# A change to a kernel

A Trainium2 kernel in raw Bass. Each change is traced through the code before it is run; then its result is given, and at the end why.

## The inputs

From the reference program:

~~~python
kernel_name = 'mk_cond_seq_d1_seqx_r2_a3c5b6'
~~~

The reference program's inputs, by name, type and shape:

~~~text
x: float32 [2, 2048, 576]
cond_1152: float32 [2, 576]
L0_cond_w_mod: float32 [576, 3456]
L0_cond_b_mod: float32 [3456]
L0_cond_w_qkv: float32 [576, 1728]
L0_cond_b_qkv: float32 [1728]
L0_cond_g_q: float32 [36]
L0_cond_g_k: float32 [36]
L0_cond_w_proj: float32 [576, 576]
L0_cond_b_proj: float32 [576]
L0_cond_w1: float32 [576, 2304]
L0_cond_b1: float32 [2304]
L0_cond_w2: float32 [2304, 576]
L0_cond_b2: float32 [576]
~~~

## The kernel

This version passes the check below. Parts that the changes do not touch are left out, as marked.

~~~python
import concourse.bass as bass
import numpy as np
from concourse import mybir
# ... lines 4 to 12 stand in the diff
AX = mybir.AxisListType
B, N, H = 2, 2048, 576
NH = 16
HD = H // NH
MLP = 4 * H
EPS = 1e-6
P = 128
KF = H // P
KT = H - KF * P
KC = KF + 1
CH = 512
TPC = CH // P
NCH = N // CH
NT = N // P
GH = 4
# ... lines 28 to 37 stand in the diff
HALF = H // 2
WS = 64.0
STEPS = NT // 2
UNITS = GH * NCH
LAG = 3
# ... lines 43 to 49 stand in the diff
    shape[axis] = n
    return v.broadcast_to(shape)
class Start:
    AHEAD = 2
    SLICED = KC + 1
    COLS = 3 * GW
    def __init__(self, nc, ctx, keep, place, ps, wq, xhi, x, c, w_mod, b_mod, w_qkv, b_qkv, g_q, g_k, b2, gates_dram):
        sb = lambda n, s, d, at: place("st_" + n, s, d, at)
        sem = lambda n: ctx.enter_context(nc.semaphore("st_" + n))
        self.nc, self.keep, self.ps, self.wq = nc, keep, ps, wq
        self.c, self.w_mod, self.b_mod, self.w_qkv, self.b_qkv = c, w_mod, b_mod, w_qkv, b_qkv
        self.g_q, self.g_k, self.b2, self.gates_dram = g_q, g_k, b2, gates_dram
# ... lines 62 to 79 stand in the diff
        self.lone_mean = sb("lone_mean", [P, 8], F32, 211072)
        self.c_loaded, self.small_loaded, self.b2_loaded = sem("c_loaded"), sem("small_loaded"), sem("b2_loaded")
        self.zeroed, self.exp_ready, self.silu_step, self.silu_ready = sem("zeroed"), sem("silu_exp"), sem("silu_step"), sem("silu_ready")
        self.gain_step, self.ident_zero, self.ident_done = sem("gain_step"), sem("ident_zero"), sem("ident_done")
# ... lines 84 to 88 left out
        self.blank, self.mean_ready, self.centred, self.high, self.low = sem("blank"), sem("mean"), sem("centred"), sem("high"), sem("low")
        self.ones_ready, self.stk_ready = sem("ones"), sem("stk_ready")
# ... lines 91 to 122 left out
        rows = self.gates_dram.rearrange("(b v n) -> b v n", b=B, v=3)
        for v, q, part in ((0, 0, 0), (1, 96, 0), (2, 96, 1)):
# ... lines 125 to 134 left out
        for p0, k, src in ((0, KF, tail), (KT, KF, tail), (0, KC, tail), (KT, KC, bias)):
# ... lines 136 to 139 left out
        part = lambda i, p0, p1: self.word[n][i][p0:p1, :].rearrange("p (t n) -> p t n", t=3)
        for k in range(KF):
            sp.dma_start(part(k, 0, P), self.of_group(self.w_qkv[k * P:(k + 1) * P, :], g)).then_inc(self.w_loaded, 16)
        for p0, i, src in ((0, KF, tail), (KT, KF, tail), (0, KC, tail), (KT, KC, bias)):
# ... lines 144 to 147 left out
        nc, sT, cT, eT, rT = self.nc, self.sT, self.cT, self.eT, self.rT
# ... lines 149 to 159 left out
        nc, keep, gain2, bound = self.nc, self.keep, self.gain2, self.bound
# ... lines 161 to 172 left out
        tiles = ([self.wm_first[:, k, :] for k in range(KC)],
                 [self.wm_low[:, k, :] for k in range(3)] + [self.wm_mid[:, :], self.wm_tail[:, :]])[s]
# ... lines 175 to 186 left out
        n, rows = 32 * (2, 4)[s], self.rows[s]
# ... lines 188 to 202 left out
        for v, add in ((0, 0.0), (1, 1.0)):
# ... lines 204 to 215 left out
        nc, mean = self.nc, self.mean[g]
# ... lines 217 to 238 left out
        st, cols, wq = self.stage[g], self.group_cols(g), self.wq
# ... lines 240 to 242 left out
        st, cols, wq = self.stage[g], self.group_cols(g), self.wq
# ... lines 244 to 246 left out
    def slice_at(self, G, u, late=0):
# ... lines 248 to 262 left out
        cols, word, wq = self.group_cols(self.AHEAD + n), self.word[n][i], self.wq
# ... lines 264 to 275 left out
        cols, word, wq = self.group_cols(self.AHEAD + n), self.word[n][i], self.wq
# ... lines 277 to 284 left out
def split_products(xhi, xlo, w, tokens, cols, bias=True):
    for k in range(KF):
        yield xhi[:, k, tokens], w[:, k, cols]
        yield xhi[:, k, tokens], w[:, KF + k, cols]
        yield xlo[:, k, tokens], w[:, k, cols]
    yield xhi[:, KF, tokens], w[:, 8, cols]
    if bias:
        yield xlo[0:97, KF, tokens], w[0:97, 9, cols]
    else:
        yield xlo[:, KF, tokens], w[:, 8, cols]
def attention_mlp(nc, keep, place, x, c, w_mod, b_mod, w_qkv, b_qkv, g_q, g_k, b2, sums_dram, den_dram, rden_dram, mods_dram, out, halves,
                  w_proj, b_proj, w1, b1, w2, gates_dram):
    with ExitStack() as ctx:
        sem = lambda n: ctx.enter_context(nc.semaphore("at_" + n))
        xf = x.rearrange("b n h -> (b n) h")
        GROUPS = B * NG
# ... lines 301 to 308 left out
        PARTS = ((0, 0, 4, 2, 0), (1, 0, 4, 4, 1), (2, 0, 2, 5, 2), (2, 2, 4, 6, 3), (3, 0, 1, 7, 4), (3, 1, 2, 8, 4), (3, 2, 3, 9, 5), (3, 3, 4, 10, 5))
        RAWS, STORED = 10, (4, 4, 2, 2, 2, 2)
        sb = lambda n, s, d, at: place("at_" + n, s, d, at)
        wq = sb("wq", [P, 10, 3 * H], F16, 0)
# ... lines 313 to 331 stand in the diff
        nmv = sb("nmv", [P, NT, 2], F32, 209664)
        nrstd = sb("nrstd", [P, 2, NT], F32, 209792)
        tssq = sb("tssq", [P, 2, QK], F32, 209920)
        diag = sb("diag", [P, P], F16, 209984)
        nmax = sb("nmax", [P, 1], F32, 210240)
        mv = sb("mv", [P, TPC, 2], F32, 210272)
        rstd = sb("rstd", [P, 2, TPC], F32, 210304)
# ... lines 339 to 345 stand in the diff
        acc = ps[:, 4:6, :].rearrange("p a n -> p (a n)")
        row_bank = lambda G: ps[:, 7 if G else 5, :]
        tile_pair = ps[:, 6:8, :].rearrange("p a n -> p (a n)")
        def tile_bank(X, c0, c1):
            return tile_pair[:, bass.ds((X % 2) * CH + c0, c1 - c0)]
        x_loaded = [sem("x_loaded0"), sem("x_loaded1")]
        stats_ready, mv_ready, var_ready, rstd_ready, y_ready = sem("stats"), sem("mv"), sem("var"), sem("rstd"), sem("y")
        xt_ready, aff_ready, xhi_ready, xlo_ready = sem("xt"), sem("aff"), sem("xhi"), sem("xlo")
        qkv_ready, raw_ready = sem("qkv"), sem("raw")
# ... lines 355 to 362 stand in the diff
        n_rows, n_hole, n_scaled, n_hat, n_hi, n_lo, n_turned = (
            sem("n_" + n) for n in ("rows", "hole", "scaled", "hat", "hi", "lo", "turned"))
        w_loaded, w_high, w_low, w_stored = sem("w_loaded"), sem("w_high"), sem("w_low"), sem("w_stored")
        SLICED = NG
        SLICES = Mlp.SLICES
        word = xy[:, 0:H].rearrange("p (a n) -> p a n", a=2)
        word_hi, word_lo = wq[:, 0:2, 0:HALF], wq[:, 2:4, 0:HALF]
# ... lines 370 to 378 stand in the diff
        hat_hi, hat_lo = ([t[:, e, HOLE:N] for t in hole] for e in range(2))
        hat_rows = [[t[:, e:e + 2, at:at + HALF] for t, e, at in zip(hole_later, es, (HOLE // 2, c, HOLE // 2))] for es, c in (((2, 4, 2), 0), ((4, 4, 4), HALF))]
# ... lines 381 to 393 left out
        def _(sp):
# ... lines 395 to 399 left out
            def turn_heads(m):
                t, i0, i1, _, n = PARTS[m]
# ... lines 402 to 426 left out
            for stored, tiles in zip(tq_stored, STORED):
                sp.wait_ge(stored, 16 * tiles)
            def store_sums(G, u):
                U = G * UNITS + u
# ... lines 431 to 439 stand in the diff
                sp.wait_ge(n_mv, r + 1)
                sp.dma_start(xy[:, 0:H], xf[N + r * P:N + r * P + P, :]).then_inc(n_loaded, 16)
# ... lines 442 to 444 left out
            def unit(G, u):
                U = G * UNITS + u
# ... lines 447 to 483 left out
                if 0 <= i < SLICES:
                    src, half, r0, cols = slices[i]
# ... lines 486 to 506 left out
            store_sums(GROUPS - 1, UNITS - 1)
            sp.wait_ge(oT_stored, OS * (GROUPS * UNITS + OT))
# ... lines 509 to 534 stand in the diff
                    pool.tensor_tensor(tssq[:, 1, :], tssq[:, 0, :], keep.head_eps[:, 0:QK], ALU.add).then_inc(t_msq, 1)
                pool.wait_ge(t_msq, X + 1)
                pool.tensor_tensor(tssq[:, 1, :], tssq[:, 1, :], keep.power[:, 0:QK], ALU.pow).then_inc(t_rstd, 1)
# ... lines 538 to 542 left out
            def power(m):
                t, i0, i1 = PARTS[m][0:3]
# ... lines 545 to 564 left out
            for k in range(KC):
                pool.wait_ge(aff_ready, k + 1)
                pool.tensor_copy(xhi[:, k, 0:CH], aff[:, k % 2, :]).then_inc(xhi_ready, 1)
                if k == 1:
# ... lines 569 to 589 stand in the diff
                    pool.wait_ge(n_mv, NT + 1)
                    pool.tensor_tensor(nrstd[:, 0, :], nmv[:, :, 1], keep.eps[:, 0:1].broadcast_to([P, NT]), ALU.add).then_inc(n_var, 1)
                    pool.wait_ge(n_var, 1)
                    pool.tensor_tensor(nrstd[:, 1, :], nrstd[:, 0, :], keep.power[:, 0:NT], ALU.pow).then_inc(n_rstd, 1)
                if (G in HAT_GROUPS and u == 0) or (G == HATS_IN and u == LATE_FROM):
# ... lines 595 to 598 left out
                    pool.tensor_scalar(scale_row[n], scale_row[n], 1.0, None, ALU.add).then_inc(n_hole, 1)
                if U + 1 < TILES:
                    tile_power(U + 1)
                if start.slice_at(G, u):
# ... lines 603 to 610 stand in the diff
            def tile_high(X):
                act.wait_ge(t_yg, X + 1)
                act.wait_ge(t_stored, 16 * X + 16)
                act.copy(tstk[:, :, 1:1 + HD], txc[:, :, :]).then_inc(t_high, 1)
            def tile_high_again():
                act.copy(tstk[:, 0:GH, 1 + 2 * HD:SW], txc[:, 0:GH, :])
# ... lines 617 to 632 stand in the diff
                act.copy(hat_hi[n][:, 0:H], xy[:, 0:H])
                act.copy(hat_hi[n][:, H:KC * P], xy[:, KF * P:H]).then_inc(n_hi, 1)
# ... lines 635 to 638 left out
            def unit(G, u, sliced=False):
                U = G * UNITS + u
                at_end = isinstance(u, int) and u == UNITS - 1
                first = isinstance(u, int) and U == 0
                X = U + 1
                tail, fresh = G < GROUPS - 1, G < GROUPS - 2 or (G == GROUPS - 2 and not at_end)
# ... lines 645 to 652 stand in the diff
                    elif s == 0:
                        act.wait_ge(start.gates_stored, 16 * 3 * B)
                    act.activation(p[:, s % NP, :], ps[:, 2 * (s % 2):2 * (s % 2) + 2, :].rearrange("p a n -> p (a n)"),
                                   ACT.Exp).then_inc(exp_done, 1)
                    if tail and s == 1:
# ... lines 658 to 664 stand in the diff
                    if hat_in(G, u):
# ... lines 666 to 688 left out
            def raw(n):
                t, i0, i1 = (n // 2, 2 * (n % 2), 2 * (n % 2) + 2) if n < RAWS - TPC else (NCH - 1, n - RAWS + TPC, n - RAWS + TPC + 1)
                act.wait_ge(qkv_ready, n + 1)
                if t >= 2 and i0 == 0:
# ... lines 693 to 700 stand in the diff
                if m:
                    act.wait_ge(ssq_ready, m)
                act.activation(sq[:, i0:i1, :], xc[:, t % 2, i0:i1, :, :].rearrange("p i e d -> p i (e d)"), ACT.Square).then_inc(sq_ready, 1)
            def high(m):
                t, i0, i1 = PARTS[m][0:3]
# ... lines 706 to 710 left out
                part, heads = stk[:, t % 2, i0:i1, :, :], xc[:, t % 2, i0:i1, :, :]
# ... lines 712 to 773 left out
            for G in range(GROUPS):
# ... lines 775 to 791 left out
                else:
                    with act.Fori(0, sliced) as u:
                        unit(G, u, True)
# ... lines 795 to 801 stand in the diff
            def tile_sum(X):
                dve.wait_ge(t_sq, X + 1)
                nc.vector.tensor_reduce(tssq[:, 0, :], txc[:, :, :], AX.X, ALU.add).then_inc(t_ssq, 1)
                if isinstance(X, int) and X in EPS_BY_POOL:
# ... lines 806 to 814 left out
            def tile_low(X):
                dve.wait_ge(t_high, 2 * X + 2)
                for e, at in ((0, 1 + HD), (GH, 1 + 2 * HD)):
                    last = nc.vector.tensor_tensor(tstk[:, e:e + GH, at:at + HD], txc[:, e:e + GH, :], tstk[:, e:e + GH, 1:1 + HD], ALU.subtract)
                last.then_inc(t_low, 1)
# ... lines 820 to 825 stand in the diff
                    return 2 * (u - half)
                if isinstance(u, int) and s in (0, 1) and half < G * UNITS + u <= UNITS:
                    return 2 * (G * UNITS + u - half) - 1
# ... lines 829 to 843 left out
            def unit(G, u, sliced=False):
                U = G * UNITS + u
                at_end = isinstance(u, int) and u == UNITS - 1
                first = isinstance(u, int) and U == 0
                X = U + 1
                tail, fresh = G < GROUPS - 1, G < GROUPS - 2 or (G == GROUPS - 2 and not at_end)
# ... lines 850 to 857 stand in the diff
                        tile_low(U)
# ... lines 859 to 1024 left out
            for G in range(GROUPS):
# ... lines 1026 to 1044 left out
                else:
                    with dve.Fori(0, sliced) as u:
                        unit(G, u, True)
# ... lines 1048 to 1053 stand in the diff
            def scores(G, U, h, qc, s):
# ... lines 1055 to 1090 stand in the diff
                    n = t * KC + k
# ... lines 1092 to 1098 left out
            def product(t, i):
# ... lines 1100 to 1103 left out
                t0 = (t * TPC + i) * P
                ops = list(split_products(xhi, xlo, wq, slice(t0, t0 + P), slice(None)))
# ... lines 1106 to 1155 left out
            pe.wait_ge(start.cols_ready, 2)
            tile_products(0, 0, 1, range(0, 14))
# ... lines 1158 to 1192 stand in the diff
                    with pe.Fori(0, GH * NT) as n:
                        g, h, i = G * GH * NT + n, n // NT, n % NT
                        if G == 0:
                            pe.wait_ge(raw_ready, RAWS)
# ... lines 1197 to 1207 left out
                        last.then_inc(g_scores, 1)
                        pe.wait_ge(g_diag, g + 1)
# ... lines 1210 to 1226 stand in the diff
    while f < end:
        h, d = f // HD, f % HD
        heads = (end - f) // HD if d == 0 else 0
        width = heads * HD if heads else min(HD - d, end - f)
# ... lines 1231 to 1237 stand in the diff
    CHUNKS = B * NCH
# ... lines 1239 to 1253 stand in the diff
        sb = lambda n, s, d, at: place("ml_" + n, s, d, at)
        sem = lambda n: ctx.enter_context(nc.semaphore("ml_" + n))
        self.nc, self.keep, self.ps, self.ends = nc, keep, ps, ends
        self.xf = x.rearrange("b n h -> (b n) h")
        self.outf = out.rearrange("b n h -> (b n) h")
        self.sums_dram, self.den_dram, self.rden_dram, self.gates_dram = sums_dram, den_dram, rden_dram, gates_dram
# ... lines 1260 to 1262 left out
        self.ohi = sb("ohi", [P, KC, CH], F16, 52992)
        self.olo = sb("olo", [P, KC, CH], F16, 58112)
        held = sb("held", [P, 2 * 3 * CH], F32, 63232)
        self.tok = held[:, 0:TPC * KC * P].rearrange("p (i n) -> p i n", i=TPC)
        self.slot = held[:, :].rearrange("p (s v n) -> p s v n", s=2, v=3)
        self.xhi = sb("xhi", [P, KC, CH], F16, 75520)
        self.xlo = sb("xlo", [P, KC, CH], F16, 80640)
        self.aff = sb("aff", [P, 2, CH], F32, 85760)
        self.gates = sb("gates", [P, B, 3, H], F32, 89856)
        self.part = sb("part", [P, 2, H], F32, 103680)
# ... lines 1273 to 1279 left out
        self.mv = sb("mv", [P, TPC, 2], F32, 209344)
        self.rstd = sb("rstd", [P, 2, TPC], F32, 209376)
# ... lines 1282 to 1288 stand in the diff
        self.xt_ready, self.aff_ready, self.xhi_ready, self.xlo_ready = (
            sem("xt"), sem("aff"), sem("xhi"), sem("xlo"))
        self.up_ready, self.gelu_done, self.hhi_ready, self.hlo_ready, self.out_ready = (
            sem("up"), sem("gelu"), sem("hhi"), sem("hlo"), sem("outr"))
        self.gates_loaded, self.b1_loaded = sem("gates_loaded"), sem("b1_loaded")
        self.blank, self.wp_loaded, self.w1_loaded, self.w2_loaded = sem("blank"), sem("wp_loaded"), sem("w1_loaded"), sem("w2_loaded")
# ... lines 1295 to 1301 stand in the diff
    def total(self, k):
        return self.slot[:, k % 2, 0, :]
# ... lines 1304 to 1317 left out
    def load_sums(self, sp, J, ks):
        for k in ks:
            rows = P if k < KF else KT
            loaded = self.held_loaded[k % 2]
# ... lines 1322 to 1330 stand in the diff
    def load_x(self, sp, J):
        sp.wait_ge(self.stored, 16 * J if J else 16)
        sp.dma_start(self.x1[:, (J % 2) * TPC:(J % 2 + 1) * TPC, :],
                     self.xf[J * CH:(J + 1) * CH, :].rearrange("(i p) n -> p i n", p=P)).then_inc(self.x_loaded, 16)
    def load_wp(self, sp):
        wp, rows = self.wp, lambda half, r0, r1: self.halves.wp[half, r0:r1, :]
        for half in range(2):
# ... lines 1338 to 1341 left out
        for half, row in ((0, 64), (1, 96)):
            sp.dma_start(wp[row:row + 1, 9, :], rows(half, H, H + 1)).then_inc(self.wp_loaded, 16)
    def load_w1(self, sp):
        w1, rows = self.w1, lambda half, r0, r1: self.halves.w1[half, r0:r1, :]
        for half in range(2):
            sp.dma_start(w1[:, half * KF:(half + 1) * KF, :], rows(half, 0, KF * P).rearrange("(k p) n -> p k n", p=P)).then_inc(self.w1_loaded, 16)
            for odd in range(2):
                side = (half + odd) % 2
# ... lines 1350 to 1352 left out
        for half in range(2):
# ... lines 1354 to 1359 left out
    def sync_early(self, sp, u):
        ends = self.ends
        if u == 0:
            sp.wait_ge(ends.t_mm, self.TILES)
            sp.wait_ge(ends.t_stored, 16 * self.TILES + 16)
            sp.wait_ge(ends.scores_ready, (self.UNITS_DONE - UNITS) * STEPS)
            sp.wait_ge(self.rden_stored, 16)
# ... lines 1367 to 1373 stand in the diff
                sp.dma_start(self.b1col[:, :], self.b1.rearrange("(f p) -> p f", p=P)).then_inc(self.b1_loaded, 16)
# ... lines 1375 to 1389 left out
        for J in range(self.CHUNKS - 1):
# ... lines 1391 to 1399 left out
        last = self.CHUNKS - 1
# ... lines 1401 to 1416 left out
        for J in range(self.CHUNKS):
# ... lines 1418 to 1449 left out
    def scalar(self, act):
        def gelu(J, f):
# ... lines 1452 to 1454 left out
            act.activation(self.g32[:, f % 2, :], self.up_bank(f), ACT.Gelu_apprx_tanh, bias=self.b1col[:, f:f + 1],
                           scale=1.0 / WS).then_inc(self.gelu_done, 1)
        act.wait_ge(self.b1_loaded, 16)
        for J in range(self.CHUNKS):
            more = J + 1 < self.CHUNKS
            for f in range(FT):
                gelu(J, f)
                if more and f in self.HIGH_AT:
                    self.high_o(act, J + 1, self.HIGH_AT[f])
# ... lines 1464 to 1474 stand in the diff
        dve.wait_ge(self.ohi_ready, J * KC + k + 1)
        self.nc.vector.tensor_tensor(self.olo[0:rows, k, :], self.total(k)[0:rows, :], self.ohi[0:rows, k, :], ALU.subtract).then_inc(self.olo_ready, 1)
# ... lines 1477 to 1479 left out
    def vector_early(self, dve, u, s):
        if u == 0 and s == 2:
# ... lines 1482 to 1489 stand in the diff
            self.low_o(dve, 0, self.LOW_IN[u])
# ... lines 1491 to 1496 left out
        if u in self.NORMAL_IN:
# ... lines 1498 to 1508 left out
            if s == 5:
                dve.wait_ge(self.first_rstd, i + 1)
                row = self.x1[:, i, :]
# ... lines 1512 to 1522 left out
        gate = self.gates[:, b, v, :].rearrange("p (h n) -> p h n", h=2)
        self.nc.vector.tensor_tensor(self.part[:, i % 2, :].rearrange("p (h n) -> p h n", h=2), pair, gate, ALU.mult).then_inc(self.pair_taken, 1)
    def add_part(self, dve, J, i, r, after):
        row = self.x1[:, (J % 2) * TPC + i, :]
# ... lines 1527 to 1531 left out
    def vector(self, dve):
        nc, keep = self.nc, self.keep
# ... lines 1534 to 1582 left out
        for J in range(self.CHUNKS):
            more = J + 1 < self.CHUNKS
            for f in range(FT):
                if J == 0 and f == FT - 1:
                    dve.wait_ge(self.rden_stored, 16 * B)
# ... lines 1588 to 1596 stand in the diff
                project(J + 1, TPC + 2 * TPC * J)
            down(J, (2 * TPC if more else TPC) + 2 * TPC * J, more)
# ... lines 1599 to 1606 left out
    def tensor_early(self, pe, u, s):
        if u in self.PROJECT_IN and self.PROJECT_AT[s]:
            i, (n0, n1) = self.PROJECT_IN[u], self.PROJECT_AT[s]
            ops = list(split_products(self.ohi, self.olo, self.wp, slice(i * P, (i + 1) * P), slice(0, H)))
# ... lines 1611 to 1628 left out
    def tensor(self, pe):
        nc, keep, ends = self.nc, self.keep, self.ends
        def by_token(i, r, ops, awaited=None):
# ... lines 1632 to 1700 left out
        for J in range(self.CHUNKS):
            more = J + 1 < self.CHUNKS
# ... lines 1703 to 1706 left out
class Keep:
    def __init__(self, ctx, nc):
        sb = lambda n, s, d: ctx.enter_context(nc.sbuf_tensor(n, s, d))
# ... lines 1710 to 1712 left out
        self.eps = sb("eps", [P, TPC], F32)
        self.head_eps = sb("head_eps", [P, TPC * QK], F32)
        self.gate = sb("gate", [P, 28], F32)
        self.ones16 = sb("ones16", [P, 1], F16)
        self.gain = sb("gain", [P, HD], F32)
# ... lines 1718 to 1724 stand in the diff
    halves = Halves(nc.dram_tensor("w_proj_halves", (2, H + 1, H), F16, kind="Internal").ap(),
                    nc.dram_tensor("w1_halves", (2, H, MLP), F16, kind="Internal").ap(),
                    nc.dram_tensor("w2_halves", (2, MLP, H), F16, kind="Internal").ap())
    with ExitStack() as ctx:
        keep = Keep(ctx, nc)
        def place(name, shape, dtype, at):
            with ExitStack() as one:
                if at:
                    one.enter_context(nc.sbuf_tensor(name + "_below", [P, at // 4], F32))
                return one.enter_context(nc.sbuf_tensor(name, shape, dtype))
# ... lines 1735 to 1738 left out
def kernel(**inputs):
# ... lines 1740 to 1750 left out
    gates_dram = nc.dram_tensor("gates_row", (B * 3 * H,), F32, kind="Internal").ap()
    dit_block(nc, *args, out, o_dram, gates_dram)
    return _run(nc, [arrays], core_ids=[0]).results[0]["out_0"]
~~~

## The check

Each version is built for the chip and then run in the instruction-level simulator with its race detector on. The run must end, and the outputs must be finite and agree with the reference within bounds. A version can fail by a data race, a semaphore race, a deadlock, NaN or inf, wrong values, a read of memory that it has not written, or a refusal by the build. The simulator fills memory that was never written with NaN and refuses most reads of bytes that still belong to an earlier tile.

## Change 1, to the kernel above

~~~diff
--- before.py
+++ after.py
@@ -4,9 +4,7 @@
 from collections import namedtuple
 from contextlib import ExitStack
 F32 = mybir.dt.float32
-F32R = mybir.dt.float32r
 F16 = mybir.dt.float16
-BF16 = mybir.dt.bfloat16
 I32 = mybir.dt.int32
 ALU = mybir.AluOpType
 ACT = mybir.ActivationFunctionType
@@ -28,10 +26,8 @@
 NG = NH // GH
 GW = GH * HD
 QK = 2 * GH
-VW = 2 * HD + 1
-VP = VW + 1
 RW = HD + 1
-RP = RW + 1
+HP = P // 2
 SW = 3 * HD + 1
 SP = 112
 FT = MLP // P
@@ -43,7 +39,7 @@
 NP = 4
 SAFE = 64.0
 OT = 2
-OS = 3 * 16
+OS = 2 * 16
 def bcast(ap, axis, n):
     v = ap.unsqueeze(axis)
     shape = list(v.shape)
@@ -62,18 +58,18 @@
         self.wm_first = sb("wm_first", [P, KC, 2 * H], F32, 75520)
         self.wm_low = sb("wm_low", [P, 3, 4 * H], F32, 75520)
         self.wm_mid = sb("wm_mid", [P, 4 * H], F32, 117504)
-        self.wm_tail = sb("wm_tail", [P, 4 * H], F32, 126720)
+        self.wm_tail = sb("wm_tail", [P, 4 * H], F32, 127232)
         self.rows = (sb("rows_first", [P, KC * P], F32, 103168), sb("rows_rest", [P, KC * P], F32, 207104))
         self.gate_rows = sb("gate_rows", [P, 2, H], F32, 159488)
         self.b2_rows = sb("b2_rows", [P, H], F32, 164096)
-        self.sT = sb("sT", [P, KC, 32], F32, 156928)
-        self.cT, self.eT, self.rT = (sb(n, [P, KC, B], F32, 157568 + 64 * i) for i, n in enumerate(("cT", "eT", "rT")))
-        self.gain2 = sb("gain2", [P, 2, HD], F32, 157760)
-        self.bound = sb("bound", [P, 2], F32, 158080)
-        self.mean = [sb(f"mean{g}", [P, self.SLICED * 8], F32, 158144 + 192 * g) for g in range(self.AHEAD)]
-        self.stage = [sb(f"stage{g}", [P, self.SLICED, self.COLS], F32, (126720, 192256)[g]) for g in range(self.AHEAD)]
+        self.sT = sb("sT", [P, KC, 32], F32, 157440)
+        self.cT, self.eT, self.rT = (sb(n, [P, KC, B], F32, 158080 + 64 * i) for i, n in enumerate(("cT", "eT", "rT")))
+        self.gain2 = sb("gain2", [P, 2, HD], F32, 158272)
+        self.bound = sb("bound", [P, 2], F32, 158592)
+        self.mean = [sb(f"mean{g}", [P, self.SLICED * 8], F32, 158656 + 192 * g) for g in range(self.AHEAD)]
+        self.stage = [sb(f"stage{g}", [P, self.SLICED, self.COLS], F32, (127232, 192256)[g]) for g in range(self.AHEAD)]
         self.tails, self.bias_hi = xhi[:, 0, N - CH:N - CH + self.COLS], xhi[:, 1, N - CH:N - CH + self.COLS]
-        later = self.later = [sb(f"later{g}", [P, QK, N // 2], F32, at) for g, at in ((2, 126720), (3, 75520))]
+        later = self.later = [sb(f"later{g}", [P, QK, N // 2], F32, at) for g, at in ((2, 127232), (3, 75520))]
         self.word = [[t[:, i, N // 4:N // 4 + self.COLS] for i in range(self.SLICED)] for t in later]
         self.word_hi = [t[:, QK - 1, N // 4:N // 4 + self.COLS // 2].bitcast(F16) for t in later]
         self.lone = sb("lone", [P, 8], F32, 211040)
@@ -313,19 +309,17 @@
         xhi = sb("xhi", [P, KC, N], F16, 34560)
         xlo = sb("xlo", [P, KC, N], F16, 55040)
         qk_even = sb("qk_even", [P, QK, N], F16, 75520)
-        v32 = sb("v32", [P, 2 * NT, GH, HD], F32, 108288)
-        qk_odd = sb("qk_odd", [P, QK, N], F16, 126720)
-        stk = sb("stk", [P, 2, TPC, QK, P], F16, 126720)
-        sq = sb("sq", [P, TPC, 2 * GW], F32, 143104)
-        xc = sb("xc", [P, 2, TPC, QK, HD], F32, 147712)
-        p = sb("p", [P, NP, 2 * CH], F32, 159488)
-        plo = sb("plo", [P, NP, 2 * CH], F32R, 175872)
+        v32 = sb("v32", [P, 2 * NT, GH, RW], F32, 108288)
+        qk_odd = sb("qk_odd", [P, QK, N], F16, 127232)
+        stk = sb("stk", [P, 2, TPC, QK, P], F16, 127232)
+        sq = sb("sq", [P, TPC, 2 * GW], F32, 143616)
+        xc = sb("xc", [P, 2, TPC, QK, HD], F32, 148224)
+        p = sb("p", [P, NP, 2 * CH], F32, 160000)
         xin = sb("xin", [P, 2 * TPC, H], F32, 159488)
         y = sb("y", [P, TPC, KC * P], F32, 177920)
         aff = sb("aff", [P, 2, CH], F32, 188160)
-        v16 = sb("v16", [P, 2, NT, VP], F16, 192256)
-        vr = sb("vr", [P, 2, NT, RP], F32R, 196992)
-        oT = sb("oT", [VW, CH], F32, 201856)
+        half = sb("half", [RW, CH], F32, 196992)
+        oT = sb("oT", [RW, CH], F32, 201856)
         tstk = sb("tstk", [P, QK, P], F16, 203904)
         txc = sb("txc", [P, QK, HD], F32, 205952)
         xy = sb("xy", [P, KC * P], F32, 207104)
@@ -339,7 +333,6 @@
         ssq = sb("ssq", [P, 2, 2, TPC * QK], F32, 210336)
         stats = sb("stats", [P, TPC, 2, 6], F32, 210848)
         nstats = stats[:, 0, :, :]
-        pgate = keep.gate[:, 16:20]
         qkT = (qk_even, qk_odd)
         ps = ctx.enter_context(nc.psum_tensor("at_ps", [P, 8, 512], F32))
         mm_bank = lambda i: ps[:, i, :]
@@ -355,8 +348,8 @@
         sq_ready, ssq_ready, msq_ready, hrstd_ready = sem("sq"), sem("ssq"), sem("msq"), sem("hrstd")
         yn_ready, yg_ready, high_ready, low_ready = sem("yn"), sem("yg"), sem("high"), sem("low")
         tq_stored = [sem(f"tq_stored{n}") for n in range(len(STORED))]
-        scores_ready, exp_done, plo_ready, pv_done = sem("scores"), sem("exp"), sem("plo"), sem("pv")
-        oT_ready, oT_stored = sem("oT"), sem("oT_stored")
+        scores_ready, exp_done, pv_done = sem("scores"), sem("exp"), sem("pv")
+        half_ready, oT_ready, oT_stored = sem("half"), sem("oT"), sem("oT_stored")
         t_mm, t_sq, t_ssq, t_msq, t_rstd, t_yn, t_yg, t_high, t_low, t_stored = (
             sem("t_" + n) for n in ("mm", "sq", "ssq", "msq", "rstd", "yn", "yg", "high", "low", "stored"))
         n_loaded, n_stats, n_mv, n_var, n_rstd = (sem("n_" + n) for n in ("loaded", "stats", "mv", "var", "rstd"))
@@ -370,9 +363,8 @@
         slices = ([(w_proj[k * P:min((k + 1) * P, H), :], halves.wp, k * P, slice(0, H)) for k in range(KC)] + [(b_proj.unsqueeze(0), halves.wp, H, slice(0, H))] +
                   [(w1[k * P:min((k + 1) * P, H), c0:c0 + H], halves.w1, k * P, slice(c0, c0 + H)) for c0 in range(0, MLP, H) for k in range(KC)] +
                   [(w2[f * P:(f + 1) * P, :], halves.w2, f * P, slice(0, H)) for f in range(FT)])
-        vh_ready, head_ready, first_head = sem("vh"), sem("head"), sem("first_head")
         g_scores, g_max, g_diag, g_row, g_done = sem("g_scores"), sem("g_max"), sem("g_diag"), sem("g_row"), sem("g_done")
-        ends = Ends(t_mm, t_yn, t_stored, scores_ready, head_ready, pv_done, exp_done, oT_ready, oT_stored)
+        ends = Ends(t_mm, t_yn, t_stored, scores_ready, pv_done, exp_done, oT_ready, oT_stored)
         start = Start(nc, ctx, keep, place, ps, wq, xhi, x, c, w_mod, b_mod, w_qkv, b_qkv, g_q, g_k, b2, gates_dram)
         rest = Mlp(nc, ctx, keep, place, ps, ends, x, sums_dram, den_dram, rden_dram, out, halves, b1, gates_dram)
         hole, hole_later = [qkT[(HATS_IN + 1) % 2], qkT[HATS_IN % 2], qkT[HATS_IN % 2]], [start.later[HATS_IN % 2], start.later[1 - HATS_IN % 2], start.later[1 - HATS_IN % 2]]
@@ -431,9 +423,8 @@
                 C, h = (G // NG) * NCH + u % NCH, (G % NG) * GH + u // NCH
                 sp.wait_ge(oT_ready, U + 1 + OT)
                 sp.wait_ge(oT_stored, OS * (U + OT))
-                for part, p0 in ((0, 0), (1, RW)):
-                    sp.dma_start(sums_dram[part, bass.ds(C, 1), bass.ds(h * HD, HD), :].rearrange("c d t -> (c d) t"),
-                                 oT[p0:p0 + HD, :]).then_inc(oT_stored, 16)
+                sp.dma_start(sums_dram[bass.ds(C, 1), bass.ds(h * HD, HD), :].rearrange("c d t -> (c d) t"),
+                             oT[0:HD, :]).then_inc(oT_stored, 16)
                 sp.dma_start(den_dram[bass.ds(C, 1), bass.ds(h, 1), :].rearrange("c h t -> (c h) t"),
                              oT[HD:RW, :]).then_inc(oT_stored, 16)
             def load_row(r):
@@ -509,26 +500,6 @@
             rest.sync(sp)
         @block.gpsimd
         def _(pool):
-            gate = lambda n: pool.tensor_tensor(pgate[:, n:n + 1], keep.eps[:, 0:1], keep.eps[:, 0:1], ALU.add)
-            def head(Hh):
-                part, h = (Hh // GH) % 2, Hh % GH
-                v = v32[:, part * NT:(part + 1) * NT, h, :]
-                pool.wait_ge(pv_done, max(Hh - 1, 0) * NCH * STEPS + 1)
-                gate(0)
-                pool.tensor_copy(vr[:, Hh % 2, :, 0:HD], v)
-                pool.tensor_copy(v16[:, Hh % 2, :, 0:HD], v).then_inc(vh_ready, 1)
-                pool.wait_ge(vh_ready, Hh)
-                gate(1)
-                pool.tensor_tensor(v16[:, Hh % 2, :, RW:VW], v, v16[:, Hh % 2, :, 0:HD], ALU.subtract).then_inc(head_ready, 1)
-            def head_of(n, t0, t1):
-                v, tiles = v32[:, t0:t1, 0, :], slice(t0, t1)
-                pool.wait_ge(raw_ready, RAWS if t1 == NT else 2 * t1 // TPC)
-                gate(2)
-                pool.tensor_copy(vr[:, 0, tiles, 0:HD], v)
-                pool.tensor_copy(v16[:, 0, tiles, 0:HD], v).then_inc(first_head, 1)
-                pool.wait_ge(first_head, 2 * n + 1)
-                gate(1)
-                pool.tensor_tensor(v16[:, 0, tiles, RW:VW], v, v16[:, 0, tiles, 0:HD], ALU.subtract).then_inc(first_head, 1)
             def tile_power(X):
                 if X in EPS_BY_POOL:
                     pool.wait_ge(t_ssq, X + 1)
@@ -569,21 +540,17 @@
                     rstd_of(1)
             rstd_of(2)
             power(0)
-            pool.wait_ge(start.low, 2)
-            pool.memset(v16[:, :, :, HD:HD + 1], 1.0)
-            pool.memset(vr[:, :, :, HD:HD + 1].bitcast(F32), 1.0).then_inc(start.ones_ready, 1)
             rstd_of(3)
             pool.wait_ge(start.rows_ready, 2)
             for a in range(2):
                 pool.memset(stk[:, a, :, 0:GH, 0:1], 0.0)
                 pool.memset(stk[:, a, :, GH:QK, 0:1], 1.0)
                 pool.memset(stk[:, a, :, :, SW:P], 0.0).then_inc(start.stk_ready, 1)
+            pool.memset(v32[:, :, :, HD:RW], 1.0).then_inc(start.ones_ready, 1)
             power(1)
-            head_of(0, 0, NT // 2)
             for m in range(2, len(PARTS)):
                 power(m)
             tile_power(0)
-            head_of(1, NT // 2, NT)
             for U in range(GROUPS * UNITS):
                 G, u = U // UNITS, U % UNITS
                 if U == RSTD_IN * UNITS:
@@ -603,8 +570,6 @@
                     start.centre_word(pool, *start.slice_at(G, u))
                 if G == GROUPS - 1:
                     rest.gpsimd_early(pool, u)
-                if u % NCH == 2 and U // NCH + 1 < B * NH:
-                    head(U // NCH + 1)
             rest.gpsimd(pool)
         @block.scalar
         def _(act):
@@ -617,16 +582,12 @@
                 act.copy(tstk[:, GH:QK, 1 + HD:1 + 2 * HD], txc[:, GH:QK, :]).then_inc(t_high, 1)
             def tile_v(X, row):
                 act.wait_ge(t_mm, X + 1)
-                act.activation(v32[:, bass.ds(row, 1), :, :].rearrange("p a h d -> p (a h d)"), tile_bank(X, 2 * GW, 3 * GW),
+                act.activation(v32[:, bass.ds(row, 1), :, 0:HD].rearrange("p a h d -> p (a h) d"), tile_bank(X, 2 * GW, 3 * GW).rearrange("p (h d) -> p h d", d=HD),
                                ACT.Copy, scale=1.0 / WS)
             def tile_square(X):
                 act.wait_ge(t_low, X + 1)
                 act.wait_ge(t_high, 2 * X + 1)
                 act.activation(txc[:, :, :].rearrange("p e d -> p (e d)"), tile_bank(X, 0, 2 * GW), ACT.Square).then_inc(t_sq, 1)
-            def keep_oT(U):
-                act.wait_ge(pv_done, U * STEPS + 1)
-                act.wait_ge(oT_stored, (U + 1) * OS)
-                act.copy(oT[:, :], acc[0:VW, bass.ds(((U + 1) % 2) * CH, CH)]).then_inc(oT_ready, 1)
             def hat_high(n, r):
                 act.wait_ge(n_hat, r + 1)
                 act.wait_ge(n_turned, 32 * r + 32)
@@ -645,8 +606,6 @@
                 row = (G % 2) * NT if at_end else ((G + 1) % 2) * NT + u + 1
                 for s in range(STEPS):
                     n = U * STEPS + s
-                    if s == LAG and not first:
-                        keep_oT(U)
                     act.wait_ge(scores_ready, n + 1)
                     if not first or s >= NP:
                         act.wait_ge(pv_done, n + 1 - NP + 1)
@@ -658,7 +617,7 @@
                         tile_high(U)
                     if tail and s == 2:
                         tile_high_again()
-                    if fresh and s == 2:
+                    if fresh and s == (4 if at_end else 2):
                         tile_v(X, row)
                     if fresh and s == 4:
                         tile_square(X)
@@ -693,8 +652,8 @@
                     act.wait_ge(low_ready, t - 1)
                     act.wait_ge(high_ready, 2 * t - 2)
                 act.copy(xc[:, t % 2, i0:i1, :, :].rearrange("p i e d -> p i (e d)"), ps[:, i0:i1, 0:2 * GW])
-                act.activation(v32[:, t * TPC + i0:t * TPC + i1, :, :].rearrange("p i h d -> p i (h d)"),
-                               ps[:, i0:i1, 2 * GW:3 * GW], ACT.Copy, scale=1.0 / WS).then_inc(raw_ready, 1)
+                act.activation(v32[:, t * TPC + i0:t * TPC + i1, :, 0:HD],
+                               ps[:, i0:i1, 2 * GW:3 * GW].rearrange("p i (h d) -> p i h d", d=HD), ACT.Copy, scale=1.0 / WS).then_inc(raw_ready, 1)
             def square(m):
                 t, i0, i1, raws, _ = PARTS[m]
                 act.wait_ge(raw_ready, raws)
@@ -795,7 +754,6 @@
                     with act.Fori(sliced, UNITS - 1) as u:
                         unit(G, u)
                 unit(G, UNITS - 1, sliced == UNITS)
-            keep_oT(GROUPS * UNITS)
             rest.scalar(act)
         @block.vector
         def _(dve):
@@ -820,6 +778,14 @@
             def word_lower(i):
                 dve.wait_ge(w_high, i + 1)
                 nc.vector.scalar_tensor_tensor(out=word_lo, in0=word, scalar=WS, in1=word_hi, op0=ALU.mult, op1=ALU.subtract).then_inc(w_low, 1)
+            def keep_sums(U):
+                bank = bass.ds(((U + 1) % 2) * CH, CH)
+                dve.wait_ge(pv_done, U * STEPS + 1)
+                dve.wait_ge(oT_ready, U - 1 + OT)
+                nc.vector.tensor_copy(half[:, :], acc[HP:HP + RW, bank]).then_inc(half_ready, 1)
+                dve.wait_ge(half_ready, U)
+                dve.wait_ge(oT_stored, (U + 1) * OS)
+                nc.vector.tensor_tensor(oT[:, :], acc[0:RW, bank], half[:, :], ALU.add).then_inc(oT_ready, 1)
             def stats_row(G, u, s):
                 half = UNITS // 2
                 if G == STATS_IN and isinstance(u, int) and u >= half and s in (4, 5):
@@ -850,8 +816,8 @@
                 for s in range(STEPS):
                     n = U * STEPS + s
                     dve.wait_ge(exp_done, n + 3)
-                    high = p[:, s % NP, :].bitcast(BF16).rearrange("p (n t) -> p n t", t=2)[:, :, 1]
-                    nc.vector.tensor_tensor(plo[:, s % NP, :], p[:, s % NP, :], high, ALU.subtract).then_inc(plo_ready, 1)
+                    if s == LAG and not first:
+                        keep_sums(U)
                     if tail and s == 0:
                         tile_normal(U)
                     if tail and s == 2:
@@ -1048,6 +1014,7 @@
                     for u in range(sliced, UNITS - 1):
                         unit(G, u)
                 unit(G, UNITS - 1, sliced == UNITS)
+            keep_sums(GROUPS * UNITS)
             rest.vector(dve)
         @block.tensor
         def _(pe):
@@ -1055,36 +1022,34 @@
                 pe.wait_ge(exp_done, U * STEPS + s + 1)
                 qk = qkT[G % 2]
                 for a in range(2):
-                    last = nc.tensor.matmul(ps[:, 2 * (s % 2) + a, :], qk[0:SW, GH + h, (2 * s + a) * P:(2 * s + a + 1) * P],
-                                            qk[0:SW, h, bass.ds(qc * CH, CH)], start=True, stop=True)
+                    for c in range(0, P, HP):
+                        key = (2 * s + a) * P + c
+                        last = nc.tensor.matmul(ps[c:c + HP, 2 * (s % 2) + a, :], qk[0:SW, GH + h, key:key + HP],
+                                                qk[0:SW, h, qc * CH:(qc + 1) * CH], start=True, stop=True)
                 last.then_inc(scores_ready, 1)
-            def sums(U, h, s):
-                pe.wait_ge(plo_ready, U * STEPS + s + 1)
+            def sums(G, U, h, s):
+                pe.wait_ge(exp_done, U * STEPS + s + 3)
+                bank = slice((U % 2) * CH, (U % 2 + 1) * CH)
                 for a in range(2):
-                    high = p[:, s % NP, a * CH:(a + 1) * CH].bitcast(BF16).rearrange("p (n t) -> p n t", t=2)[:, :, 1]
-                    nc.tensor.matmul(acc[0:VW, bass.ds((U % 2) * CH, CH)],
-                                     v16[:, h % 2, 2 * s + a, 0:VW], high,
-                                     start=(s == 0 and a == 0), stop=False, skip_group_check=True)
-                    last = nc.tensor.matmul(acc[0:RW, bass.ds((U % 2) * CH, CH)],
-                                            vr[:, h % 2, 2 * s + a, 0:RW],
-                                            plo[:, s % NP, a * CH:(a + 1) * CH],
-                                            start=False, stop=(s == STEPS - 1 and a == 1), skip_group_check=True)
+                    last = nc.tensor.matmul(acc[a * HP:a * HP + RW, bank], v32[:, (G % 2) * NT + 2 * s + a, h, :], p[:, s % NP, a * CH:(a + 1) * CH],
+                                            start=(s == 0), stop=(s == STEPS - 1))
                 last.then_inc(pv_done, 1)
             def tile_products(X, t, G, some):
-                ops = list(split_products(xhi, xlo, wq, bass.ds(t * P, P), slice(None)))
-                g = G % NG
+                halves_of = [list(split_products(xhi, xlo, wq, slice(t * P + c, t * P + c + HP), slice(None))) for c in range(0, P, HP)]
+                g, count = G % NG, len(halves_of[0])
                 if some.start == 0:
-                    if isinstance(t, int) and t == 0 and G in (1, 2, 3):
+                    if t == 0 and G in (1, 2, 3):
                         pe.wait_ge(*((start.low, 2) if G == 1 else (start.w_low, start.SLICED * (G - 1))))
-                    if not isinstance(X, int) or X >= 2:
+                    if X >= 2:
                         pe.wait_ge(t_yn, X)
                     if G == NG:
                         pe.wait_ge(n_turned, 32 * t + 64)
                 for n in some:
-                    l, rhs = ops[n]
-                    last = nc.tensor.matmul(tile_bank(X, 0, 3 * GW), l, rhs[:, g * 3 * GW:(g + 1) * 3 * GW],
-                                            start=(n == 0), stop=(n == len(ops) - 1))
-                if some.stop == len(ops):
+                    for c, ops in zip(range(0, P, HP), halves_of):
+                        l, rhs = ops[n]
+                        last = nc.tensor.matmul(tile_bank(X, 0, 3 * GW)[c:c + HP], l, rhs[:, g * 3 * GW:(g + 1) * 3 * GW],
+                                                start=(n == 0), stop=(n == count - 1))
+                if some.stop == count:
                     last.then_inc(t_mm, 1)
             def turn(t, ks):
                 for k in ks:
@@ -1158,35 +1123,29 @@
             tile_products(1, 1, 1, range(0, 14))
             pe.wait_ge(start.gain_step, 4)
             pe_unsafe = pe.value_load(keep.unsafe[0:1, 0:1], min_val=0, max_val=1)
-            def attend(G, h, qc):
-                u = h * NCH + qc
-                U = G * UNITS + u
-                fixed = isinstance(qc, int)
-                first, at_end = fixed and U == 0, fixed and u == UNITS - 1
+            def attend(G, u):
+                h, qc, U = u // NCH, u % NCH, G * UNITS + u
+                at_end = u == UNITS - 1
                 fresh = G < GROUPS - 2 or (G == GROUPS - 2 and not at_end)
                 for s in range(STEPS):
-                    if first and s == 0:
+                    if U == 0 and s == 0:
                         pe.wait_ge(raw_ready, RAWS)
                         pe.wait_ge(start.ones_ready, 1)
-                    if first and (s in (0, 2) or s >= 4):
+                    if U == 0 and (s in (0, 2) or s >= 4):
                         n = s // 2 if s < 4 else s - 2
                         pe.wait_ge(tq_stored[n], 16 * STORED[n])
-                    if fixed and u == 0 and G and s == 0:
+                    if u == 0 and G and s == 0:
                         pe.wait_ge(t_stored, 16 * G * NT + 16)
                     scores(G, U, h, qc, s)
-                    if first and s in (LAG, STEPS - 1):
-                        pe.wait_ge(first_head, 2 if s == LAG else 4)
-                    elif s == LAG and fixed:
-                        pe.wait_ge(head_ready, G * GH + h)
                     if s == LAG:
                         pe.wait_ge(oT_ready, U - 1 + OT)
                     if s >= LAG:
-                        sums(U, h, s - LAG)
-                    elif not first:
-                        sums(U - 1, (h - 1) % GH if fixed and qc == 0 else h, s - LAG + STEPS)
-                    if fresh and s < 2 and not first:
+                        sums(G, U, h, s - LAG)
+                    elif U:
+                        sums((U - 1) // UNITS, U - 1, (U - 1) % UNITS // NCH, s - LAG + STEPS)
+                    if fresh and s < 2 and U:
                         tile_products(U + 1, 0 if at_end else u + 1, G + (2 if at_end else 1), range(7 * s, 7 * s + 7))
-                    if G == GROUPS - 1 and fixed:
+                    if G == GROUPS - 1:
                         rest.tensor_early(pe, u, s)
             for G in range(GROUPS):
                 with pe.If(pe_unsafe > 0):
@@ -1210,17 +1169,10 @@
                         nc.tensor.matmul(row_bank(G)[0:1, 0:P], keep.ones16[:, 0:1], diag[:, :], start=True, stop=True).then_inc(g_row, 1)
                     pe.wait_ge(g_done, (G + 1) * GH * NT)
                     pe.nop()
-                if G == GROUPS - 1:
-                    for u in range(UNITS):
-                        attend(G, u // NCH, u % NCH)
-                    continue
-                for h in range(GH):
-                    attend(G, h, 0)
-                    with pe.Fori(1, NCH if h + 1 < GH else NCH - 1) as qc:
-                        attend(G, h, qc)
-                attend(G, GH - 1, NCH - 1)
+                for u in range(UNITS):
+                    attend(G, u)
             for s in range(STEPS - LAG, STEPS):
-                sums(GROUPS * UNITS - 1, GH - 1, s)
+                sums(GROUPS - 1, GROUPS * UNITS - 1, GH - 1, s)
             rest.tensor(pe)
 def head_rows(k):
     f, end = k * P, min((k + 1) * P, H)
@@ -1231,7 +1183,7 @@
         yield f - k * P, f - k * P + width, h, max(heads, 1)
         f += width
 Halves = namedtuple("Halves", "wp w1 w2")
-Ends = namedtuple("Ends", "t_mm t_yn t_stored scores_ready head_ready pv_done exp_done oT_ready oT_stored")
+Ends = namedtuple("Ends", "t_mm t_yn t_stored scores_ready pv_done exp_done oT_ready oT_stored")
 class Mlp:
     UNITS_DONE = B * NG * UNITS
     TILES = (B * NG - 1) * NT
@@ -1239,15 +1191,15 @@
     DW = NH * N // P
     SLICES = KC + 1 + KC * (MLP // H) + FT
     DEN_IN, INVERT_IN = 12, 14
-    ADD_IN, LOW_IN = ({u: k for k, u in enumerate(at)} for at in ((1, 3, 4, 5, 7), (2, 4, 5, 6, 8)))
+    MULTIPLY_IN, LOW_IN = ({u: k for k, u in enumerate(at)} for at in ((1, 3, 4, 5, 7), (2, 4, 5, 6, 8)))
     SUMS_AT = {2: 2, 4: 3, 5: 4}
-    MULTIPLY_IN = HIGH_IN = ADD_IN
+    HIGH_IN = MULTIPLY_IN
     PROJECT_IN = {9 + i: i for i in range(TPC)}
     PROJECT_AT = (None, None, (0, 3), (3, 6), (6, 8), (8, 10), (10, 12), (12, 14))
     NORMAL_IN = {10 + i: i for i in range(TPC)}
     TURN_IN = 14
     TURN_AT, AFFINE_AT, LOW_X_AT = ({s: k for k, s in enumerate(at)} for at in ((0, 1, 3, 4, 6), (1, 2, 4, 5, 7), (2, 3, 5, 6)))
-    ADD_AT, HIGH_AT, LOW_AT = ({f + at: k for k, f in enumerate((1, 4, 8, 11, 14))} for at in (0, 1, 2))
+    MULTIPLY_AT, HIGH_AT, LOW_AT = ({f + at: k for k, f in enumerate((1, 4, 8, 11, 14))} for at in (0, 1, 2))
     LATE = 4
     WITH_DOWN = ((0, 1), (2, 3), (4,), ())
     def __init__(self, nc, ctx, keep, place, ps, ends, x, sums_dram, den_dram, rden_dram, out, halves, b1, gates_dram):
@@ -1282,7 +1234,7 @@
         self.b1col = sb("b1col", [P, FT], F32, 209408)
         self.held_loaded, self.x_loaded, self.stored = [sem("held_loaded0"), sem("held_loaded1")], sem("x_loaded"), sem("stored")
         self.den_loaded, self.rden_ready, self.rden_stored = sem("den_loaded"), sem("rden"), sem("rden_stored")
-        self.added, self.o_ready, self.ohi_ready, self.olo_ready = sem("added"), sem("o"), sem("ohi"), sem("olo")
+        self.o_ready, self.ohi_ready, self.olo_ready = sem("o"), sem("ohi"), sem("olo")
         self.pair_ready, self.pair_taken, self.x1_ready = sem("pair"), sem("pair_taken"), sem("x1r")
         self.stats_ready, self.mv_ready, self.var_ready, self.rstd_ready, self.y_ready, self.x1b_ready = (
             sem("stats"), sem("mv"), sem("var"), sem("rstd"), sem("y"), sem("x1b"))
@@ -1295,7 +1247,7 @@
         self.first_stats, self.first_mv, self.first_var, self.first_rstd, self.first_y = (
             sem("first_stats"), sem("first_mv"), sem("first_var"), sem("first_rstd"), sem("first_y"))
         sides = lambda k: (0,) if k < KF else (0, KT)
-        loads = [len(sides(k)) * (2 + len(list(head_rows(k)))) for k in range(KC)]
+        loads = [len(sides(k)) * (1 + len(list(head_rows(k)))) for k in range(KC)]
         self.sides = sides
         self.per_chunk = [sum(loads[a::2]) for a in range(2)]
         self.so_far = [sum(loads[k % 2:k + 1:2]) for k in range(KC)]
@@ -1322,9 +1274,8 @@
             if k >= 2:
                 sp.wait_ge(self.olo_ready, J * KC + k - 1)
             for side in self.sides(k):
-                for part in range(2):
-                    sp.dma_start(self.slot[side:side + rows, k % 2, part, :],
-                                 self.sums_dram[part, J:J + 1, k * P:k * P + rows, :].rearrange("c d t -> (c d) t")).then_inc(loaded, 16)
+                sp.dma_start(self.slot[side:side + rows, k % 2, 0, :],
+                             self.sums_dram[J:J + 1, k * P:k * P + rows, :].rearrange("c d t -> (c d) t")).then_inc(loaded, 16)
                 for p0, p1, h, heads in head_rows(k):
                     den = self.rden_dram[J:J + 1, h:h + heads, :].rearrange("c h t -> (c h) t")
                     sp.dma_start(self.slot[side + p0:side + p1, k % 2, 2, :], bcast(den, 1, (p1 - p0) // heads)).then_inc(loaded, 16)
@@ -1367,7 +1318,7 @@
             self.load_sums(sp, 0, (0, 1))
             self.load_wp(sp)
         if u == 1:
-            sp.wait_ge(ends.head_ready, B * NH - GH - 1)
+            sp.wait_ge(ends.pv_done, (self.UNITS_DONE - UNITS) * STEPS + 1)
             self.load_x(sp, 0)
             sp.dma_start(self.gates[:, :, :, :].rearrange("p b v n -> p (b v n)"), bcast(self.gates_dram, 0, P)).then_inc(self.gates_loaded, 16)
             with self.nc.allow_non_contiguous_dma(reason="a short vector"):
@@ -1464,11 +1415,8 @@
             if more:
                 for k in range(KC):
                     self.affine(act, J + 1, k)
-    def add_o(self, dve, J, k):
+    def multiply_o(self, dve, J, k):
         dve.wait_ge(self.held_loaded[k % 2], 16 * (self.per_chunk[k % 2] * J + self.so_far[k]))
-        self.nc.vector.tensor_tensor(self.total(k), self.total(k), self.slot[:, k % 2, 1, :], ALU.add).then_inc(self.added, 1)
-    def multiply_o(self, dve, J, k):
-        dve.wait_ge(self.added, J * KC + k + 1)
         self.nc.vector.tensor_tensor(self.total(k), self.total(k), self.slot[:, k % 2, 2, :], ALU.mult).then_inc(self.o_ready, 1)
     def low_o(self, dve, J, k):
         rows = P if k < KF else KT
@@ -1482,8 +1430,6 @@
             dve.wait_ge(self.ends.t_mm, self.TILES)
             self.nc.vector.memset(self.wp[64:P, 9, :], 0.0).then_inc(self.blank, 1)
             self.nc.vector.memset(self.olo[64:P, KF, :], 1.0)
-        if u in self.ADD_IN and s == 3:
-            self.add_o(dve, 0, self.ADD_IN[u])
         if u in self.MULTIPLY_IN and s == 5:
             self.multiply_o(dve, 0, self.MULTIPLY_IN[u])
         if u in self.LOW_IN and s == 1:
@@ -1588,9 +1534,8 @@
                 hidden(J, f)
                 if J == 0 and f == FT // 2:
                     self.invert_den(dve, 1)
-                if more and f in self.ADD_AT:
-                    self.add_o(dve, J + 1, self.ADD_AT[f])
-                    self.multiply_o(dve, J + 1, self.ADD_AT[f])
+                if more and f in self.MULTIPLY_AT:
+                    self.multiply_o(dve, J + 1, self.MULTIPLY_AT[f])
                 if more and f in self.LOW_AT:
                     self.low_o(dve, J + 1, self.LOW_AT[f])
             if more:
@@ -1718,7 +1663,7 @@
         self.unsafe = sb("unsafe", [P, 1], I32)
         self.cols = sb("cols", [P, B, 4, KC], F32)
 def dit_block(nc, x, c, w_mod, b_mod, w_qkv, b_qkv, g_q, g_k, w_proj, b_proj, w1, b1, w2, b2, out, o_dram, gates_dram):
-    sums_dram = nc.dram_tensor("head_sums", (2, B * NCH, H, CH), F32, kind="Internal").ap()
+    sums_dram = nc.dram_tensor("head_sums", (B * NCH, H, CH), F32, kind="Internal").ap()
     den_dram = nc.dram_tensor("head_den", (B * NCH, NH, CH), F32, kind="Internal").ap()
     rden_dram = nc.dram_tensor("head_rden", (B * NCH, NH, CH), F32, kind="Internal").ap()
     mods_dram = nc.dram_tensor("mod_rows", (2, H), F32, kind="Internal").ap()
~~~

### Trace

1. Hunks in order.
- Constants: F32R, BF16, VW, VP, RP dropped; HP = 64; OS 48 to 32.
- Start: wm_tail, sT..mean, stage0, later[0] move up 512 bytes.
- attention_mlp: v32 gets RW = 37 columns; qk_odd, stk, sq, xc, p move; plo, v16, vr go; `half` added; oT has 37 rows.
- sp: one sums DMA plus one den DMA per unit.
- pool: head, head_of and gates removed; ones memset goes to v32.
- act: tile_v and raw write 0:HD; keep_oT removed; tile_v moves to s == 4 at a group's end.
- dve: plo removed, keep_sums added.
- pe: scores and tile_products split in 64-column halves; PV in fp32 to partitions 0 and 64; loops unrolled.
- Mlp: add_o removed, load counts cut, head_ready wait replaced by pv_done; sums_dram loses its part dimension.

2. Space. v32 is 32·4·37·4 = 18944, so 108288..127232. qk_odd and later[0] are 32768, ending at 160000. stk ends 143616, sq 148224, xc 157440, and sT begins there. sT ends 158080, gain2 158560, bound starts 158592, mean ends 159040, below 159488. p ends 176384. half is 196992..199040, oT 201856..203904, and tstk follows. These areas meet without collision.

3. New overlays. qk_odd's last 512 bytes now cover the start of xin and gate_rows at 159488. Those bytes belong to e = 7, tokens 1792..2047, stored only for late odd-group tiles. Act has waited `start.gates_stored` in the first unit before its first exp, and the stores follow act's tile_high. Closed.

4. Does v32 part 0 now hit wm_mid at 117504? Row 15 occupies 117168..117760, so 256 bytes do. Row 15 is written by raw(9). raw(6), earlier on act, waits `high_ready` for 2·3-2 = 4, hence part 1's high, which depends on power(1). Pool issues power(1) after `wait_ge(start.rows_ready, 2)`. The wm rows are consumed by then. The ones memset is behind the same wait.

5. Ones column. The memset fills [:, :, :, 36:37] of all 32 rows; act writes only 0:36 afterwards, so the column lasts. PE waits `ones_ready` 1 and `raw_ready` RAWS at U == 0. In raw, [i, h, d] has three free dimensions on both sides; tile_v merges a count-1 dimension with h. The shapes match.

6. PV. lhsT is [128, 37] F32, rhs is [128, 512] F32, and the output takes partitions 0..36 or 64..100. The Trainium skill says a `first_mm` clears the written quadrants of one bank: 0-63 for a = 0, 64-127 for a = 1. Each half starts at s == 0, so neither clears the other.

7. PV waits: `exp_done` at U·8+s+3. The existing offset of two means exp n is done. Act reuses a p slot after pv_done ≥ n-2, which with the offset of one means sum n-4+1... Recount: initial value 1, so n-2 means n-3 sums done, indices 0..n-4. Exactly the old occupant of the slot. Closed.

8. PE now reads v32 directly, so tile_v may race. Middle trip u = 5: row 6 of the other half, whose group finished. u = 0 writes row 1 of the previous group's half while PE may still read its rows 14 and 15: a different row, and row 1 was read one unit before. At u = 15 the row is (G%2)·16, in the half being read; PE reads it at sums s = 0. Act at s == 4 has waited pv_done ≥ U·8+2, so U·8+1 sums are done, index U·8 included. The move to s == 4 closes this; at s == 2 it would have been open.

9. Is the v32 write seen by PE? Row 15 is written at u = 14, s = 2. Later exps and the square follow it on act, a strict FIFO; PE waits exp_done, and also t_stored at group start. The at-end tile_v precedes tile_square in code, so t_sq and t_yn still cover its PSUM read.

10. keep_sums(1): pv_done ≥ 9 means unit 0's eight sums are done. oT_ready ≥ 2 is the initial value. It reads bank ((1+1)%2) = 0, which unit 0 used. half_ready reaches 1 before its wait for 1. keep_sums(64) waits oT_ready 65, the count after keep_sums(63), so `half` is free. keep_sums(128) waits pv_done 1025 and reads bank 1, as unit 127 wrote. The add has one PSUM and one SBUF input, both starting in quadrant 0. PE at unit U, s = 3 waits oT_ready U+1, i.e. keep_sums(U-1), before reusing that bank.

11. oT reuse: oT_stored ≥ (U+1)·32 covers stores through unit U-2, two DMAs each. The initial OT·OS increment stands in unprinted lines, as does the dve loop opening of G = 0; no guess at them. Can dve block here? Formerly act blocked at the same step before exp s = 3, on which dve waited, so no new cycle follows inside the groups.

12. Name `half`: stats_row binds its own local and the sp unit its own; keep_sums is a sibling function and sees the buffer.

13. scores: four matmuls into partitions 0..63 and 64..127 of each bank, keys (2s+a)·128+c. The increment sits on the last one; the skill states matmuls complete in program order. tile_products: 14 products for each half, start and stop per half, t_mm on the last. X = U+1, t = u+1, or 0 at the end with G+2: ints now, and every wait is kept.

14. Removed pool waits: pv_done and raw_ready gated only the copies in the printed text. Whether gpsimd_early leaned on them is unprinted.

15. Mlp: loads per side are 1 + head_rows, matching one sums DMA. multiply_o takes over the held_loaded wait. Chunk 0 of x1 loads after pv_done ≥ 897: 896 sums, all of group 6, so v32's even half is free. x1's address is unprinted. The final rest.sync follows the wait for all oT stores.

16. No fault is found. The riskiest access is the at-end tile_v into row 0 of the half in use, closed by act's `pv_done` wait at s == 4. Remaining doubt lies in unprinted placements and initial counts. The forecast is a pass.

Verdict before the run: it passes the check (chance of passing: 83 in 100).

### Result

The version passed the check. It also gave the right result on a Trainium2 chip.

## Why change 1 passed

A near version failed with a data race:

~~~text
RaceCondition: Single-core race (core 0)
WRITE(at_half) without proper synchronization with prior op READ(at_half) which is DVE instruction #1246, but this WRITE is only synchronized with DVE instructions through #1245.
Prior Instruction I-8687 : DVE TensorTensor wait:S[at_oT_stored]>=3584 out=[dt.float32@at_oT_set:[[512, 37], [1, 512]]] in=[dt.float32@at_ps_set+2048:[[4096, 37], [1, 512]], dt.float32@at_half_set:[[512, 37], [1, 512]]] op=AluOpType.add  update:S[at_oT]++1
Current Instruction I-8736 : DVE TensorCopy wait:S[at_pv]>=897 out=[dt.float32@at_half_set:[[512, 37], [1, 512]]] in=[dt.float32@at_ps_set+264704:[[4096, 37], [1, 512]]]  update:S[at_half]++1
~~~

From that version to this one:

~~~diff
--- before.py
+++ after.py
@@ -782,4 +782,5 @@
                 bank = bass.ds(((U + 1) % 2) * CH, CH)
                 dve.wait_ge(pv_done, U * STEPS + 1)
+                dve.wait_ge(oT_ready, U - 1 + OT)
                 nc.vector.tensor_copy(half[:, :], acc[HP:HP + RW, bank]).then_inc(half_ready, 1)
                 dve.wait_ge(half_ready, U)
~~~

The easiest place to break is `half`, one buffer reused every unit. `keep_sums(U)` overwrites it with `tensor_copy`, while the add of `keep_sums(U - 1)` reads it on the same engine. `dve.wait_ge(oT_ready, U - 1 + OT)` orders the two. That add increments `oT_ready`. With an initial count of OT = 2, inferred from the paired waits, the count after it is U + 1, exactly the wait.

The near version lacks only that line. Its current instruction waits `at_pv` >= 897 = 112·8 + 1, so it is the copy of U = 112. The prior one waits `at_oT_stored` >= 3584 = 112·32, so it is the add of U = 111. The missing wait would be 113, the count that add produces. `dve.wait_ge(half_ready, U)` comes after the copy and orders that copy before its own add.

The deciding rule is from the message: program order on the DVE does not synchronise a write with an earlier read. The Trainium skill's VectorE page says DRAIN does not make a same-engine read-after-write safe; it reports no measurement of this write-after-read. Earlier units probably escaped through other DVE waits in the `tail` work, which the last group lacks. The near version's effect on a chip: not run.

The trace in hindsight. The forecast was right. Step 10 decided it: "keep_sums(64) waits oT_ready 65", which is 2 + 63, so the previous add is done. Step 2 is false in "These areas meet without collision": `stage[1]` is 6·432·4 = 10368 bytes, 192256..202624, and covers all of `half` and the start of `oT`. PE's `start.low` wait of 2 precedes the sums that `keep_sums(1)` waits for. Step 4's "The wm rows are consumed by then" rests on unprinted increments of `rows_ready`; steps 11, 14 and 15 name left-out lines. The pass settles, for the checker, the doubts on initial counts, `gpsimd_early` and the address of `x1`.

To carry over. When a change adds a single scratch buffer rewritten each trip by the Vector engine, check that a wait or an explicit drain orders the new write after the previous trip's read, and where the wait is on that reader's increment, match its count to it.
